# A change to a kernel

A Trainium2 kernel in raw Bass. Each change is traced through the code before it is run; then its result is given, and at the end why.

## The inputs

From the reference program:

~~~python
kernel_name = 'mk_flamingo_gated_d1_seqx_r4_ce8df3'
~~~

The reference program's inputs, by name, type and shape:

~~~text
x: float32 [4, 512, 512]
ctx_1024: float32 [4, 512, 256]
g_xattn: float32 [1]
g_ffn: float32 [1]
L0_xattn_in_proj_w: float32 [512, 256]
L0_xattn_conv_w: float32 [512, 4]
L0_xattn_conv_b: float32 [512]
L0_xattn_x_proj_w: float32 [48, 512]
L0_xattn_dt_proj_w: float32 [512, 16]
L0_xattn_dt_proj_b: float32 [512]
L0_xattn_A_log: float32 [512, 16]
L0_xattn_D: float32 [512]
L0_ffn_gate_w: float32 [16, 512]
L0_ffn_w13: float32 [16, 704, 512]
L0_ffn_w2: float32 [16, 512, 352]
L0_ffn_sw13: float32 [1408, 512]
L0_ffn_sw2: float32 [512, 704]
~~~

## The kernel

This version passes the check below. Parts that the changes do not touch are left out, as marked.

~~~python
from contextlib import ExitStack
import concourse.bass as bass
from concourse import mybir
F32 = mybir.dt.float32
F32R = mybir.dt.float32r
I32 = mybir.dt.int32
U32 = mybir.dt.uint32
ALU = mybir.AluOpType
ACT = mybir.ActivationFunctionType
AX = mybir.AxisListType
P = 128
NB, L, H = 4, 512, 512
DM, DI, DS, DR, DC = 256, 512, 16, 16, 4
J = DI // P
TC = L // P
KC = DM // P
E, TOPK, I = 16, 6, 352
# ... lines 18 to 25 left out
TT = TOKENS // P
# ... lines 27 to 31 left out
HALF = TT // 2
# ... lines 33 to 40 left out
PE_LEAD = {0: [("inproj", "pre", 0), ("inproj", "pre", 1), ("inproj", "pre", 2), ("inproj", "pre", 3), ("xproj", "pre", 0), ("xproj2", "pre", 0), ("inproj", "next", 0), ("dt", "pre", 0), ("dt", "pre", 1), ("dt", "pre", 2), ("dt", "pre", 3), ("bt", "pre", 0), ("dut", "pre", 0), ("dut", "pre", 1), ("dut", "pre", 2), ("dut", "pre", 3)]}
PE_FIRST = {0: [("inproj", "pre", 1)], 1: [("inproj", "pre", 2)], 2: [("inproj", "pre", 3)], 4: [("xproj", "pre", 0), ("xproj2", "pre", 0)],
            5: [("dt", "pre", 0)], 6: [("dt", "pre", 1), ("dt", "pre", 2)], 7: [("dt", "pre", 3)], 8: [("bt", "pre", 0)],
            9: [("inproj", "next", 0), ("inproj", "next", 1)], 10: [("inproj", "next", 2)], 11: [("inproj", "next", 3)], 12: [("dut", "pre", 0)],
            13: [("dut", "pre", 1)], 14: [("szt", "own", 0), ("dut", "pre", 2), ("szt", "own", 1), ("szt", "own", 2)],
            15: [("dut", "pre", 3), ("szt", "own", 3)]}
PE_SECOND = {0: [("xproj", "pre", 0), ("xproj2", "pre", 0)], 2: [("dt", "pre", 0), ("dt", "pre", 1)], 3: [("dt", "pre", 2)],
             5: [("dt", "pre", 3), ("bt", "pre", 0)], 7: [("inproj", "next", 0)],
             8: [("xlt", "epi", 0), ("inproj", "next", 1), ("xlt", "epi", 1), ("inproj", "next", 2)], 9: [("xlt", "epi", 2)],
             10: [("inproj", "next", 3), ("xlt", "epi", 3)], 11: [("gate", "epi", 0), ("dut", "pre", 0)], 12: [("gate2", "epi", 0)],
             13: [("dut", "pre", 1), ("szt", "own", 0)], 14: [("dut", "pre", 2), ("szt", "own", 1)],
             15: [("szt", "own", 2), ("dut", "pre", 3), ("szt", "own", 3)]}
PE_THIRD = {0: [("xproj", "pre", 0), ("xproj2", "pre", 0)], 1: [("dt", "pre", 0), ("dt", "pre", 1)], 3: [("dt", "pre", 2)], 5: [("dt", "pre", 3)],
            8: [("bt", "pre", 0), ("xlt", "epi", 0)],
            9: [("xlt", "epi", 1), ("xlt", "epi", 2), ("xlt", "epi", 3), ("gate", "epi", 0), ("dut", "pre", 0), ("gate2", "epi", 0)],
            12: [("dut", "pre", 1), ("szt", "own", 0), ("dut", "pre", 2), ("szt", "own", 1)], 13: [("szt", "own", 2), ("dut", "pre", 3)],
# ... lines 57 to 98 stand in the diff
            15: [("gate", "end", 1), ("match", "last", 0), ("gate", "end", 2), ("match", "last", 1)]}
POOL_LEAD = {0: [("delta", "pre", 0), ("delta", "pre", 1), ("delta", "pre", 2), ("du", "pre", 0), ("du", "pre", 1), ("delta", "pre", 3), ("du", "pre", 2), ("du", "pre", 3)]}
POOL_FIRST = {6: [("delta", "pre", 0)], 8: [("delta", "pre", 1), ("du", "pre", 0)], 11: [("delta", "pre", 2), ("du", "pre", 1), ("du", "pre", 2)],
              13: [("delta", "pre", 3)], 14: [("du", "pre", 3)]}
POOL_SECOND = {0: [("x2", "epi", 0), ("x2", "epi", 1)], 2: [("x2", "epi", 2)], 5: [("x2", "epi", 3)], 6: [("delta", "pre", 0), ("delta", "pre", 1)],
               7: [("delta", "pre", 2), ("delta", "pre", 3), ("du", "pre", 0)], 11: [("du", "pre", 1)], 12: [("du", "pre", 2)],
               14: [("du", "pre", 3)]}
POOL_THIRD = {0: [("x2", "epi", 0), ("x2", "epi", 1)], 1: [("x2", "epi", 2)], 2: [("x2", "epi", 3), ("delta", "pre", 0)], 5: [("delta", "pre", 1)],
              7: [("delta", "pre", 2)], 8: [("du", "pre", 0)], 9: [("delta", "pre", 3), ("du", "pre", 1)], 11: [("du", "pre", 2)],
              12: [("du", "pre", 3)]}
POOL_LAST = {2: [("x2", "epi", 0), ("x2", "epi", 1), ("x2", "epi", 2), ("x2", "epi", 3)]}
SP_LEAD = {0: [("load", "next", 0), ("xrow", "pre", 0), ("xproj", "pre", 0)]}
SP_FIRST = {0: [("load", "next", 0)], 6: [("xrow", "pre", 0)], 7: [("xproj", "pre", 0)]}
SP_SECOND = {0: [("load", "next", 0)], 2: [("xproj", "pre", 0)], 3: [("x2", "epi", 0)], 7: [("rows", "epi", 0), ("xrow", "pre", 0)]}
SP_THIRD = {2: [("xproj", "pre", 0)], 3: [("x2", "epi", 0)], 7: [("rows", "epi", 0), ("xrow", "pre", 0)], 12: [("weights", "late", 0)]}
SP_LAST = {3: [("x2", "epi", 0)], 6: [("rows", "epi", 0)], 9: [("weights", "late", 0)], 15: [("weights", "end", 0)]}
# ... lines 115 to 117 left out
ACT_WORK = by_run(ACT_LEAD, ACT_FIRST, ACT_SECOND, ACT_THIRD, ACT_LAST)
DVE_WORK = by_run(DVE_LEAD, DVE_FIRST, DVE_SECOND, DVE_THIRD, DVE_LAST)
POOL_WORK = by_run(POOL_LEAD, POOL_FIRST, POOL_SECOND, POOL_THIRD, POOL_LAST)
SP_WORK = by_run(SP_LEAD, SP_FIRST, SP_SECOND, SP_THIRD, SP_LAST)
def batch_steps(work, b):
    out = []
    for n in range(DS):
        if b >= 0:
            out.append(("step", b, n))
        for kind, whose, i in work[b].get(n, ()):
            q = {"pre": b + 1, "next": b + 2, "epi": b - 1, "late": b - 2, "end": b - 1, "last": b, "own": b, "both": b}[whose]
# ... lines 129 to 131 left out
def bank_order():
    out = {}
    for b in range(-1, NB):
        for kind, q, i in batch_steps(PE_WORK, b):
            if kind not in ("step", "gate2", "xproj2"):
# ... lines 137 to 140 left out
def use(kind, i, q):
    return ORDER[kind, i, q] % 2, ORDER[kind, i, q] // 2
def stage_a(eng, work, handlers, between=None):
    def run(b):
        for kind, q, i in batch_steps(work, b):
            if kind in handlers:
                handlers[kind](q, i)
    run(-1)
    if between:
        between()
    for b in range(NB):
        run(b)
def mamba_moe(nc, x, ctxT, g_x, g_f, inT, convw, convb, xpT, dtwT, dtb, alog, dvec,
# ... lines 154 to 156 left out
    c_d = nc.dram_tensor("c_rows", (NB, DS, L), F32, kind="Internal").ap()
# ... lines 158 to 161 left out
    with ExitStack() as ctx:
        def alloc(stack, name, shape, dt=F32):
            return stack.enter_context(nc.sbuf_tensor(name, shape, dt))
        def sem(name):
            return ctx.enter_context(nc.semaphore(name))
        banks = [ctx.enter_context(nc.psum_tensor(f"bank{i}", [P, 512], F32)) for i in range(8)]
        ysum, dbu, misc = banks[0:4], banks[4:6], banks[6:8]
# ... lines 169 to 181 left out
        rank = alloc(ctx, "rank", [P, E, TT])
# ... lines 183 to 194 left out
        sw = alloc(mem, "sw", [P, J, L])
# ... lines 196 to 214 left out
        delta, duT, u = (delta0, delta1), (duT0, duT1), (u0, u1)
        iota16 = alloc(mem, "iota16", [P, DS])
        cw = alloc(mem, "cw", [P, J, DC])
        cb = alloc(mem, "cb", [P, J])
        dtbias = alloc(mem, "dtbias", [P, J])
        dsk = alloc(mem, "dsk", [P, J])
        aneg = alloc(mem, "aneg", [P, J, DS])
        aexp = alloc(mem, "aexp", [P, J, DS])
# ... lines 223 to 237 left out
        nmr = alloc(mem, "nmr", [P, TC])
# ... lines 239 to 241 left out
        btn = alloc(mem, "btn", [P, TC, DS])
        btc = alloc(mem, "btc", [P, TC, DS])
# ... lines 244 to 293 left out
        xrow_in = sem("xrow_in")
        full = [sem("misc_full0"), sem("misc_full1")]
        gone = [sem("misc_gone0"), sem("misc_gone1")]
        stats_done = sem("stats_done")
        lnv_done = sem("lnv_done")
        lnv2_done = sem("lnv2_done")
        rstd_done = sem("rstd_done")
        nmr_done = sem("nmr_done")
        bst_done = sem("bst_done")
        conv_done = sem("conv_done")
        silu_done = sem("silu_done")
        siluz_done = sem("siluz_done")
# ... lines 306 to 312 stand in the diff
        sw_done = sem("sw_done")
        st_done = sem("st_done")
        delta_done = sem("delta_done")
        du_done = sem("du_done")
        btc_done = sem("btc_done")
        g_done = sem("g_done")
        turned = sem("turned")
        dA_done = sem("dA_done")
        scanned = sem("scanned")
        hc_done = sem("hc_done")
        summed = sem("summed")
        y_done = sem("y_done")
# ... lines 325 to 373 left out
        def at_least(eng, s, v):
            if isinstance(v, int) and v <= 0:
                return
            eng.wait_ge(s, v)
        waited = {e: sem(f"waited_{e}") for e in ("sp", "act", "dve", "pe", "pool")}
        def apart(eng, s, v, who):
            at_least(eng, s, v)
            if not isinstance(v, int):
                eng.sem_inc(waited[who], 1)
# ... lines 383 to 395 left out
        def of_first(stage, j, q):
            return ysum[j] if q == 0 else misc[use(stage, j, q)[0]]
        block = ctx.enter_context(nc.Block())
        @block.sync
        def _(sp):
            lead = [(inw, inT.rearrange("(k p) e -> p k e", p=P)), (cw, convw.rearrange("(j p) c -> p j c", p=P)),
                    (cb, convb.rearrange("(j p) -> p j", p=P))]
            consts = [(xpw, xpT.rearrange("(k p) m -> p k m", p=P)), (dtw, dtwT), (dtbias, dtb.rearrange("(j p) -> p j", p=P)),
# ... lines 404 to 415 left out
            def load(q, _):
                if q == 0:
                    return
                bank, m = use("inproj", 3, q - 1)
                sp.wait_ge(full[bank], m + 1)
# ... lines 421 to 427 left out
            def xproj(q, _):
                bank, m = use("xproj", 0, q)
                apart(sp, gone[bank], m + 1, "sp")
                sp.dma_start(c_d[bass.ds(q, 1)].rearrange("a n t -> (a n) t"), xd[CP:CP + DS, :]).then_inc(cd_stored, 16)
            def c_row(b, n):
                if n == 0:
                    apart(sp, cd_stored, 16 * (b + 1), "sp")
                apart(sp, hc_done, (b * DS + n - 3) * J, "sp")
                src = c_d[bass.ds(b, 1), n, :].rearrange("a t -> (a t)")
                sp.dma_start(crow[:, n % 4, :], src.partition_broadcast(P)).then_inc(crow_in[n % 4], 16)
            def step(b, n):
                if n + 3 < DS:
                    c_row(b, n + 3)
                elif b < NB - 1:
                    c_row(b + 1, n + 3 - DS)
                if b == NB - 1 and n == 2:
                    sp.wait_ge(dA_done, b * DS * J)
                    sp.wait_ge(g_done, b * DS)
                    sp.wait_ge(summed, (b - 1) * DS * J + J * J)
                    fetch(0)
                if b == NB - 1 and n == DS - 1:
                    bank, m = use("szt", 3, b)
                    sp.wait_ge(full[bank], m + 1)
                    for t in range(4):
                        x_load(t)
            def x2(b, _):
# ... lines 454 to 467 left out
            def fetch(e):
                at_least(sp, wl_done, e)
# ... lines 470 to 477 left out
            stage_a(sp, SP_WORK, {"load": load, "xrow": xrow_, "xproj": xproj, "step": step, "x2": x2, "rows": rows, "weights": weights}, first_rows)
            x2(NB - 1, 0)
# ... lines 480 to 494 left out
        def _(act):
# ... lines 496 to 503 left out
            def evacuate(stage, i, q, dst, cols, parts=P):
                bank, m = use(stage, i, q)
                apart(act, full[bank], m + 1, "act")
                nc.scalar.copy(dst, misc[bank][0:parts, 0:cols]).then_inc(gone[bank], 1)
            def rstd_(b, _):
                own = not (isinstance(b, int) and b == NB)
                before = not (isinstance(b, int) and b == 0)
                if own:
                    apart(act, stats_done, b + 1, "act")
                    nc.scalar.activation(lnv[:], bag[:, :, 1], ACT.Ln, bias=eps[:]).then_inc(lnv_done, 1)
                if before:
                    apart(act, bag2_done, b, "act")
                    nc.scalar.activation(lnv2[:], bag2[:, :, 1], ACT.Ln, bias=eps[:]).then_inc(lnv2_done, 1)
                if own:
# ... lines 518 to 522 left out
            def inproj(q, j):
                bank, m = use("inproj", j, q)
                act.wait_ge(full[bank], m + 1)
                if j == 0:
                    at_least(act, summed, (q - 2) * DS * J + J * J if q > 1 else 0)
                nc.scalar.activation(u[q % 2][:, j, :], of_first("inproj", j, q)[:], ACT.Copy, scale=cw[:, j, 3:4]).then_inc(tap_done, 1)
            def silu(q, _):
                for j in range(J):
                    bank, m = use("inproj", j, q)
                    act.wait_ge(gone[bank], m + 1)
                    uj = u[q % 2][:, j, :]
                    nc.scalar.activation(uj, uj, ACT.Silu, bias=cb[:, j:j + 1]).then_inc(silu_done, 1)
            def exp_and_ln(*_):
                act.preload_act_table_set(EXP_AND_LN)
            def siluz(b, _):
                apart(act, nmr_done, b + 1, "act")
                if b > 0:
                    bank, m = use("szt", 3, b - 1)
                    act.wait_ge(full[bank], m + 1)
                for j in range(J):
                    nc.scalar.activation(sz[:, j, :], xrow[:, bass.ds(b % 2, 1), j, :].rearrange("p a t -> p (a t)"),
                                         ACT.Silu, bias=nmr[:, j:j + 1], scale=rstd[:, j:j + 1]).then_inc(siluz_done, 1)
            def xproj(q, _):
                at_least(act, cd_stored, 16 * q)
                if not (isinstance(q, int) and q == 0):
                    bank, m = use("bt", 0, q - 1)
                    act.wait_ge(full[bank], m + 1)
                evacuate("xproj", 0, q, xd[:], L, XP)
                if q == 0:
                    setup()
            def bt(q, _):
                evacuate("bt", 0, q, btn[:].rearrange("p c n -> p (c n)"), TC * DS)
            def decay(q, j):
                bank, m = use("dt", j, q)
# ... lines 557 to 565 stand in the diff
                    at_least(act, xadd_done, TC * (q - 1))
                act.wait_ge(se_done, J * q + j + 1)
                nc.scalar.activation(du[:, j, :], sw[:, j, :], ACT.Ln, bias=one[:]).then_inc(sw_done, 1)
            def norm(b, _):
                act.wait_ge(nmr2_done, b + 1)
                act.wait_ge(rows_stored, 16 * (b + 1))
# ... lines 572 to 582 stand in the diff
                at_least(act, y_done, TC * (b - 1) + t + 1)
                nc.scalar.activation(szT[:, t, :], misc[bank][:], ACT.Copy, scale=tgx[:, 0:1]).then_inc(gone[bank], 1)
                act.sem_inc(szt_done, 1)
            def step(b, n):
                if n == 0:
                    bank, m = use("dut", 3, b)
                    act.wait_ge(gone[bank], m + 1)
                    at_least(act, g_done, DS * b)
                    nc.scalar.copy(btc[:], btn[:]).then_inc(btc_done, 1)
                    apart(act, btc_done, b + 1, "act")
                    bank, m = use("dut", 2, b)
                    apart(act, gone[bank], m + 1, "act")
                    apart(act, delta_done, J * (b + 1), "act")
                apart(act, turned, J * (b * DS + n - 1), "act")
                for t in range(TC - 1):
                    g = nc.scalar.activation(gt[:, n % 2, t, :], duT[b % 2][:, t, :],
                                             ACT.Copy, scale=btc[:, t, n:n + 1])
                g = nc.scalar.activation(bdiag[:, n % 2, :], ident[:], ACT.Copy, scale=btc[:, TC - 1, n:n + 1])
                g.then_inc(g_done, 1)
                if b == 0 and n == 0:
                    act.wait_ge(setup_dve, 2)
                for j in range(J):
                    at_least(act, scanned, (b * DS + n - 2) * J + j + 1)
                    nc.scalar.activation(dA[:, 4 * (n % 2) + j, :], delta[b % 2][:, j, :],
                                         ACT.Exp, scale=aneg[:, j, n:n + 1]).then_inc(dA_done, 1)
                if b == NB - 1 and n == 7:
                    act.wait_ge(delta_done, J * NB)
                    act.wait_ge(summed, (b - 1) * DS * J + J * J)
                    split_high(0, 0)
            def xlt(b, t):
                evacuate("xlt", t, b, xlT[:, t, :, :].rearrange("p k m -> p (k m)"), H)
            def gate(b, _):
                bank, m = use("gate", 0, b)
                act.wait_ge(gone[bank], m + 1)
                nc.scalar.activation(ex[:], lgs[:], ACT.Exp).then_inc(exp_done, 1)
            def split_high(e, t):
                mine = WCOLS if isinstance(e, int) else WCOLS - SHARE
                apart(act, raw_in, 16 * (e + 1), "act")
# ... lines 621 to 627 stand in the diff
                act.dma_start(wraw[:], wall[bass.ds(e, 1)].rearrange("a p c -> p (a c)")).then_inc(raw_in, 16)
            def x_high(t, s):
                act.wait_ge(xt_turned, t + 1)
                at_least(act, up_done, t - 1)
                nc.scalar.copy(xh[:, s, :], banks[4][:]).then_inc(xh_done, 1)
            def gate_up(t, s):
                act.wait_ge(up_done, t + 1)
                at_least(act, am_done, t - 1)
                nc.scalar.activation(sg[:, s, :], banks[2 * s][:, 0:I], ACT.Silu).then_inc(sg_done, 1)
            def a_high(t, s):
                act.wait_ge(am_turned, t + 1)
                at_least(act, down_done, t - 1)
                nc.scalar.copy(ah[:, s, :], banks[5][:, 0:IP]).then_inc(ah_done, 1)
            def y_out(t, slot):
# ... lines 642 to 644 left out
                nc.scalar.copy(ys[:, slot, :], banks[7][:]).then_inc(ys_done, 1)
# ... lines 646 to 649 left out
            def last_xlt(t):
                act.wait_ge(epi_full, t + 1)
                nc.scalar.copy(xlT[:, t, :, :].rearrange("p k m -> p (k m)"), banks[6][:]).then_inc(epi_gone, 1)
# ... lines 653 to 655 left out
            for t in range(1, PEELED):
# ... lines 657 to 666 left out
                if t == 2:
                    norm(NB - 1, 0)
# ... lines 669 to 697 left out
        def _(pool):
            def step(b, n):
                pool.wait_ge(crow_in[n % 4], 16 * (b * (DS // 4) + n // 4 + 1))
                for j in range(J):
                    i = (b * DS + n) * J + j
                    pool.wait_ge(scanned, i + 1)
                    at_least(pool, summed, i - 3)
                    nc.gpsimd.tensor_tensor(hc[:, j, :], hs[:, j, :], crow[:, n % 4, :], ALU.mult).then_inc(hc_done, 1)
                if b == NB - 1 and n >= 8:
                    if n == 8:
                        pool.wait_ge(wh_done, 2)
                        pool.wait_ge(delta_done, J * NB)
                        pool.wait_ge(cd_stored, 16 * NB)
                        pool.wait_ge(summed, b * DS * J + J * J)
                    low_piece(0, n - 8, 8)
            def low_piece(e, k, pieces):
                size, base = WCOLS // pieces, (e % 2) * 2 * WCOLS
                at = k * size
                low = nc.gpsimd.tensor_tensor(w[:, base + WCOLS + at:base + WCOLS + at + size], wraw[:, at:at + size],
                                              w[:, base + at:base + at + size], ALU.subtract)
                if k == pieces - 1:
                    low.then_inc(wl_done, 1)
            def x2_(b, t):
                pool.wait_ge(y_done, TC * b + t + 1)
# ... lines 722 to 728 stand in the diff
                pool.wait_ge(st_done, i + 1)
                nc.gpsimd.tensor_tensor(dj, dj, (st1, st2)[j % 2][:], ALU.subtract).then_inc(raised, 1)
            def du_(q, j):
                i = J * q + j
                pool.wait_ge(delta_done, i + 1)
                pool.wait_ge(silu_done, i + 1)
                nc.gpsimd.tensor_tensor(du[:, j, :], delta[q % 2][:, j, :], u[q % 2][:, j, :], ALU.mult).then_inc(du_done, 1)
            stage_a(pool, POOL_WORK, {"step": step, "x2": x2_, "delta": delta_, "du": du_})
            def split_low(e):
                at = (e % 2) * 2 * WCOLS
                apart(pool, wh_done, 2 * (e + 1), "pool")
                nc.gpsimd.tensor_tensor(columns(w, at + WCOLS, WCOLS), wraw[:], columns(w, at, WCOLS), ALU.subtract).then_inc(wl_done, 1)
# ... lines 741 to 749 left out
            def add(t, s):
# ... lines 751 to 754 left out
                pool.indirect_dma_start(out_rows, bass.IndirectOffsetOnAxis(ap=which, axis=0), ys[:, s, :], None,
                                        bounds_check=TOKENS - 1, oob_is_err=False, compute_op=ALU.add).then_inc(added[s], 16)
# ... lines 757 to 778 left out
            for t in range(NS):
                if t == NS - 3:
                    pool.wait_ge(wts_stored, 16 * NB)
                for late in FIRST_ROWS.get(t, ()):
                    gather(late, late % 4)
# ... lines 784 to 787 left out
                add(t, t % 4)
# ... lines 789 to 795 left out
            with pool.Fori(0, groups - 2) as i:
                for k in range(4):
# ... lines 798 to 801 left out
                    add(t, k)
            rest = tiles_but_12(pool) + 4
            for k in range(8):
# ... lines 805 to 808 left out
                add(rest + k, k % 4)
        @block.vector
        def _(dve):
# ... lines 812 to 826 left out
            def stats(q, _):
# ... lines 828 to 836 left out
            def nmr_(b, _):
                if b > 0:
                    dve.wait_ge(rstd2_done, b)
                    at_least(dve, norm_done, TC * (b - 1))
                    nc.vector.scalar_tensor_tensor(out=nmr2[:], in0=bag2[:, :, 0], scalar=-1.0, in1=rstd2[:],
                                                   op0=ALU.mult, op1=ALU.mult).then_inc(nmr2_done, 1)
                if b < NB:
                    dve.wait_ge(rstd_done, b + 1)
                    nc.vector.scalar_tensor_tensor(out=nmr[:], in0=bag[:, :, 0], scalar=-1.0, in1=rstd[:],
                                                   op0=ALU.mult, op1=ALU.mult).then_inc(nmr_done, 1)
            def inproj(q, j):
                bank, m = use("inproj", j, q)
                dve.wait_ge(tap_done, J * q + j + 1)
                uj = u[q % 2][:, j, :]
                for k in (2, 1, 0):
                    late = 3 - k
                    if late > 1:
                        dve.wait_ge(conv_done, 2 * (J * q + j) + late - 1)
                    nc.vector.scalar_tensor_tensor(out=uj[:, late:L], in0=of_first("inproj", j, q)[:, 0:L - late], scalar=cw[:, j, k:k + 1],
# ... lines 856 to 861 stand in the diff
                at_least(dve, raised, 2 * (i - 1))
                nc.vector.tensor_scalar((st1, st2)[j % 2][:], sw[:, j, :], 1.0, -1.0, ALU.add, ALU.add).then_inc(st_done, 1)
            def delta_(q, j):
                i, dj = J * q + j, delta[q % 2][:, j, :]
                dve.wait_ge(sw_done, i + 1)
                dve.wait_ge(raised, 2 * (i + 1))
                nc.vector.tensor_tensor(dj, dj, du[:, j, :], ALU.add).then_inc(delta_done, 1)
            def step(b, n):
                for j in range(J):
                    i = (b * DS + n) * J + j
                    dve.wait_ge(dA_done, i + 1)
                    dve.wait_ge(turned, i + 1)
                    at_least(dve, hc_done, i - 3)
                    nc.vector.tensor_tensor_scan(hs[:, j, :], dA[:, 4 * (n % 2) + j, :], dbu[j % 2][:], 0.0,
                                                 ALU.mult, ALU.add).then_inc(scanned, 1)
            def y_(b, _):
                if b == NB - 1:
                    bank, m = use("szt", 3, b)
                else:
                    bank, m = use("dut", 3, b + 1)
                dve.wait_ge(full[bank], m + 1)
                bank, m = use("szt", 3, b)
                dve.wait_ge(gone[bank], m + 1)
                dve.wait_ge(summed, (b + 1) * DS * J)
# ... lines 886 to 890 left out
            def stats2(b, _):
# ... lines 892 to 895 left out
            def gate(b, part):
# ... lines 897 to 903 left out
                if part == 0:
                    bank, m = (0, 0) if last else use("gate", 0, b)
                    at = banks[6] if last else misc[bank]
# ... lines 907 to 909 left out
                    else:
                        dve.wait_ge(full[bank], m + 1)
                    chained(nc.vector.tensor_reduce(mx[:], logits, AX.X, ALU.max))
                    nc.vector.tensor_tensor(lgs[:], logits, mx[:].unsqueeze(2).to_broadcast([P, TC, E]),
                                            ALU.subtract).then_inc(epi_gone if last else gone[bank], 1)
# ... lines 915 to 920 left out
                chained(nc.vector.tensor_reduce(sm[:], ex[:], AX.X, ALU.add))
# ... lines 922 to 931 left out
            def gate_late(b, chained):
# ... lines 933 to 936 left out
                chained(nc.vector.tensor_reduce(chosen, eq[:], AX.X, ALU.add))
                chained(nc.vector.tensor_tensor(sc[:], chosen, sc[:], ALU.mult))
                chained(nc.vector.tensor_reduce(s6[:], m8[:, :, 0:TOPK], AX.X, ALU.add))
                chained(nc.vector.tensor_scalar(s6[:], s6[:], 1e-20, None, ALU.add))
                chained(nc.vector.reciprocal(r6[:], s6[:]))
                chained(nc.vector.tensor_scalar(r6g[:], r6[:], tgf[:, 0:1], None, ALU.mult))
                at_least(dve, wts_stored, 16 * b)
# ... lines 944 to 949 left out
            def rank_tokens(part, counts, done, value):
# ... lines 951 to 953 left out
                own, sums = rank[:, :, at:at + HALF], upto[:, :, at:at + HALF]
                if part == 0:
                    chained(nc.vector.memset(rank[:], 0.0))
                chained(nc.vector.tensor_copy(own, total))
                chained(nc.vector.tensor_tensor_scan(upto[:].rearrange("p e c -> p (e c)"), reset[:].rearrange("p e c -> p (e c)"),
                                                     rank[:].rearrange("p e c -> p (e c)"), 0.0, ALU.mult, ALU.add))
                chained(nc.vector.tensor_tensor(place[:], sums, own, ALU.subtract))
                nc.vector.tensor_tensor(ranki[:], place[:], before, ALU.add).then_inc(done, 1)
# ... lines 962 to 964 left out
            def place_tokens():
                chained(nc.vector.tensor_scalar(highi[:], ranki[:], 7, None, ALU.arith_shift_right))
                chained(nc.vector.tensor_scalar(lowi[:], ranki[:], P - 1, None, ALU.bitwise_and))
                chained(nc.vector.scalar_tensor_tensor(out=place[:], in0=lowi[:], scalar=float(NR), in1=highi[:], op0=ALU.mult, op1=ALU.add))
                chained(nc.vector.tensor_tensor(place[:], place[:], first_e[:].unsqueeze(2).to_broadcast([P, E, HALF]), ALU.add))
            def match_choices(q):
                mine = place[:, :, q % 2 * TC:(q % 2 + 1) * TC].rearrange("p e c -> p c e")
                chained(nc.vector.tensor_tensor(eqb[:], choice[:, q * TC:(q + 1) * TC].unsqueeze(3).to_broadcast([P, TC, TOPK, E]),
                                                iotab[:].unsqueeze(1).unsqueeze(1).to_broadcast([P, TC, TOPK, E]), ALU.is_equal))
                chained(nc.vector.tensor_tensor(eqb[:], eqb[:], mine.unsqueeze(2).to_broadcast([P, TC, TOPK, E]), ALU.mult))
                chained(nc.vector.tensor_reduce(posf[:], eqb[:], AX.X, ALU.add))
                nc.vector.tensor_copy(posi[:, q * TC * TOPK:(q + 1) * TC * TOPK].rearrange("p (k c) -> p c k", c=TC),
                                      posf[:]).then_inc(pos_ready, 1)
            def rank_early(b, _):
                bank, m = use("count", 0, b)
                dve.wait_ge(plan_in, 16 * N_PLAN)
                dve.wait_ge(full[bank], m + 1)
                rank_tokens(0, misc[bank], gone[bank], m + 1)
# ... lines 983 to 989 stand in the diff
                chained(nc.vector.tensor_copy(count_e[:], upto[:, :, TT - 1]))
                chained(nc.vector.tensor_tensor(over[:], count_e[:].unsqueeze(2).to_broadcast([P, E, TT]),
                                                steps[:].unsqueeze(1).to_broadcast([P, E, TT]), ALU.is_gt))
                chained(nc.vector.tensor_reduce(tiles_e[:], over[:], AX.X, ALU.add))
                chained(nc.vector.tensor_scalar(tiles_e[:], tiles_e[:], 1.0, None, ALU.max))
                chained(nc.vector.tensor_tensor_scan(end_e[:], one_e[:], tiles_e[:], float(NS), ALU.mult, ALU.add))
                chained(nc.vector.tensor_scalar(lasti[:], end_e[:, E - 1:E], 3.0, None, ALU.add))
                chained(nc.vector.tensor_scalar(fours[:, 0:1], lasti[:], 2, None, ALU.arith_shift_right))
                chained(nc.vector.tensor_scalar(fours[:, 1:2], fours[:, 0:1], 4.0, -12.0, ALU.mult, ALU.add))
                chained(nc.vector.tensor_scalar(fours[:, 0:1], fours[:, 0:1], -float(NS // 4), None, ALU.add))
            def number_experts():
                chained(nc.vector.tensor_tensor(past[:], tileno[:, 0, :].unsqueeze(2).to_broadcast([P, NT, E - 1]),
                                                end_e[:, 0:E - 1].unsqueeze(1).to_broadcast([P, NT, E - 1]), ALU.is_ge))
                chained(nc.vector.tensor_reduce(slot[:], past[:], AX.X, ALU.add))
            def number_tiles():
                chained(nc.vector.tensor_tensor(past[:], past[:], tiles_e[:, 0:E - 1].unsqueeze(1).to_broadcast([P, NT, E - 1]), ALU.mult))
                chained(nc.vector.tensor_reduce(begin[:], past[:], AX.X, ALU.add))
                chained(nc.vector.tensor_tensor(begin[:], tileno[:, 0, :], begin[:], ALU.subtract))
                chained(nc.vector.scalar_tensor_tensor(out=column[:], in0=slot[:], scalar=float(TT), in1=begin[:], op0=ALU.mult, op1=ALU.add))
                chained(nc.vector.tensor_scalar(meta[:, 4, :], column[:], float(-NS), 0.0, ALU.add, ALU.max))
            def fill_table():
                chained(nc.vector.tensor_tensor(slot[:], slot[:], tileno[:, 1, :], ALU.add))
                chained(nc.vector.tensor_scalar(meta[:, 0, :], slot[:], 1.0, None, ALU.add))
# ... lines 1013 to 1020 left out
                nc.vector.scalar_tensor_tensor(out=meta[:, 2, :], in0=slot[:], scalar=1.0, in1=fresh[:],
                                               op0=ALU.add, op1=ALU.mult).then_inc(meta_ready, 1)
            def x_low(t, s):
                dve.wait_ge(xh_done, t + 1)
                at_least(dve, up_done, t - 1)
                nc.vector.tensor_tensor(xl[:, s, :], banks[4][:], xh[:, s, :], ALU.subtract).then_inc(xl_done, 1)
            def take_weight(t, s4, m=None):
# ... lines 1028 to 1032 left out
                at_least(dve, am_done, t - 1)
# ... lines 1034 to 1041 left out
            def multiply(t, s):
                dve.wait_ge(sg_done, t + 1)
                dve.wait_ge(cc_done, t + 1)
                at_least(dve, am_turned, t - 1)
                nc.vector.scalar_tensor_tensor(out=am[:, s, 0:I], in0=sg[:, s, :], scalar=cc[:, s:s + 1],
                                               in1=banks[1 + 2 * s][:, 0:I], op0=ALU.mult, op1=ALU.mult).then_inc(am_done, 1)
            def a_low(t, s):
                dve.wait_ge(ah_done, t + 1)
                at_least(dve, down_done, t - 1)
# ... lines 1051 to 1067 left out
            def tile(t, s4, gathers=False, adds=False, m=None):
# ... lines 1069 to 1071 left out
                if isinstance(t, int) and t < NS:
                    for late in FIRST_ROWS.get(t, ()):
                        gather_ids(late, late % 4)
# ... lines 1075 to 1082 left out
            y_(NB - 1, 0)
# ... lines 1084 to 1088 left out
            stats2(NB - 1, 0)
            dve.wait_ge(pad_done, 1)
            multiply(0, 0)
            for t in range(1, PEELED):
# ... lines 1093 to 1103 left out
                if 6 <= t < 9:
                    gate(NB - 1, t - 6)
# ... lines 1106 to 1139 left out
        def _(pe):
            pe.wait_ge(lead_in, 16 * N_LEAD)
            def claim(stage, i, q, own=False):
                bank, m = use(stage, i, q)
                if not own:
                    at_least(pe, gone[bank], m)
                return misc[bank], full[bank]
            def inproj(q, j):
                pe.wait_ge(ctx_in, 16 * (q + 1))
                _, done = claim("inproj", j, q, q == 0)
                for k in range(KC):
                    mm = nc.tensor.matmul(of_first("inproj", j, q)[:], inw[:, k, j * P:(j + 1) * P], ctxt[:, k, :], start=k == 0, stop=k == KC - 1)
# ... lines 1152 to 1160 left out
            def xproj(q, _):
                bank, _ = claim("xproj", 0, q)
                project(q, bank, range(0, J // 2))
            def xproj2(q, _):
                bank, _ = use("xproj", 0, q)
                project(q, misc[bank], range(J // 2, J)).then_inc(full[bank], 1)
            def dt(q, j):
                if j == 0:
                    xb, xm = use("xproj", 0, q)
                    pe.wait_ge(gone[xb], xm + 1)
                _, done = claim("dt", j, q, q == 0)
                if q == 0:
                    pe.wait_ge(gone[use("inproj", j, 0)[0]], use("inproj", j, 0)[1] + 1)
                nc.tensor.matmul(of_first("dt", j, q)[:], dtw[:, j * P:(j + 1) * P], xd[DTP:DTP + DR, :], start=True, stop=True).then_inc(done, 1)
            def bt(q, _):
                bank, done = claim("bt", 0, q)
                if not (isinstance(q, int) and q == 0):
                    apart(pe, btc_done, q, "pe")
                for t in range(TC):
                    mm = nc.tensor.transpose(bank[:, t * DS:(t + 1) * DS], xd[BP:BP + DS, t * P:(t + 1) * P], ident[BP:BP + DS, BP:BP + DS])
                mm.then_inc(done, 1)
            def dut(q, j):
                pe.wait_ge(du_done, J * q + j + 1)
                bank, done = claim("dut", j, q)
                for t in range(TC):
                    mm = nc.tensor.transpose(bank[:, t * P:(t + 1) * P], du[:, j, t * P:(t + 1) * P], ident[:])
                mm.then_inc(done, 1)
# ... lines 1188 to 1191 left out
            def add_product(b, n, j):
                cols = slice(j * P, (j + 1) * P)
                if n == 0 and j == 0:
                    at_least(pe, y_done, TC * b)
# ... lines 1196 to 1198 left out
                pe.wait_ge(hc_done, (b * DS + n) * J + j + 1)
                for t in range(TC):
                    mm = nc.tensor.matmul(ysum[t][:, cols], hc[:, j, t * P:(t + 1) * P], ident[:], start=n == 0 and j == 0, stop=n == DS - 1,
                                          is_transpose=True, skip_group_check=True)
                mm.then_inc(summed, 1)
            def step(b, n):
                before = (b, n - 1) if n else None if isinstance(b, int) and b == 0 else (b - 1, DS - 1)
                pe.wait_ge(g_done, b * DS + n + 1)
                for j in range(J):
                    at_least(pe, scanned, (b * DS + n) * J + j - 1)
                    for t in range(TC):
                        if t < TC - 1:
                            mm = nc.tensor.transpose(dbu[j % 2][:, t * P:(t + 1) * P], gt[:, n % 2, t, j * P:(j + 1) * P], ident[:])
                        else:
                            mm = nc.tensor.matmul(dbu[j % 2][:, t * P:(t + 1) * P], duT[b % 2][:, t, j * P:(j + 1) * P],
# ... lines 1214 to 1217 left out
            def szt(b, t):
                pe.wait_ge(siluz_done, J * (b + 1))
                bank, done = claim("szt", t, b)
# ... lines 1221 to 1223 left out
            def xlt(b, t):
                pe.wait_ge(norm_done, TC * b + t + 1)
                bank, done = claim("xlt", t, b)
# ... lines 1227 to 1229 left out
            def gate(b, _):
                xb, xm = use("xlt", 3, b)
                pe.wait_ge(gone[xb], xm + 1)
                bank, _ = claim("gate", 0, b)
                gate_tiles(bank, 0)
            def gate2(b, _):
                bank, m = use("gate", 0, b)
                gate_tiles(misc[bank], TC // 2).then_inc(full[bank], 1)
# ... lines 1238 to 1252 left out
            stage_a(pe, PE_WORK, {"xproj2": xproj2, "count": count, "inproj": inproj, "xproj": xproj, "bt": bt, "dt": dt, "dut": dut, "step": step,
                                 "szt": szt, "xlt": xlt, "gate": gate, "gate2": gate2})
            def last_xlt(t):
                pe.wait_ge(norm_done, TC * (NB - 1) + t + 1)
                if t == 0:
                    pe.wait_ge(gone[0], ENDS[0])
# ... lines 1259 to 1270 left out
            def turn_x(t, s, m=None):
                rows_in(pe, t, s, m, "pe")
                if isinstance(t, int) and t == 0:
                    pe.wait_ge(scanned, NB * DS * J - 1)
                at_least(pe, xl_done, t)
# ... lines 1276 to 1278 left out
            def up(t, s, chunks, off):
                gate_bank, up_bank = banks[2 * s], banks[1 + 2 * s]
                if chunks[0] == 0:
                    pe.wait_ge(xl_done, t + 1)
                    at_least(pe, am_done, t - 1)
# ... lines 1284 to 1291 left out
            def turn_a(t, s):
                pe.wait_ge(am_done, t + 1)
                at_least(pe, al_done, t)
# ... lines 1295 to 1297 left out
            def down(t, s, off):
                pe.wait_ge(al_done, t + 1)
                at_least(pe, ys_done, t)
                if isinstance(t, int) and t == 0:
                    pe.wait_ge(gone[1], ENDS[1])
# ... lines 1303 to 1322 left out
            for j in range(J - 1):
                add_product(NB - 1, DS - 1, j)
            turn_x(0, 0)
            add_product(NB - 1, DS - 1, J - 1)
# ... lines 1327 to 1356 left out
def kernel(**inputs):
# ... lines 1358 to 1365 left out
    xpT[:, BP:BP + DS] = xp[DR:DR + DS].T
    xpT[:, CP:CP + DS] = xp[DR + DS:].T
# ... lines 1368 to 1379 left out
    arrays = {
# ... lines 1381 to 1384 left out
        "ident_d": np.eye(P, dtype=np.float32), "iota_d": np.tile(np.arange(DS, dtype=np.float32), (P, 1)),
# ... lines 1386 to 1396 left out
~~~

## The check

Each version is built for the chip and then run in the instruction-level simulator with its race detector on. The run must end, and the outputs must be finite and agree with the reference within bounds. A version can fail by a data race, a semaphore race, a deadlock, NaN or inf, wrong values, a read of memory that it has not written, or a refusal by the build. The simulator fills memory that was never written with NaN and refuses most reads of bytes that still belong to an earlier tile.

## Change 1, to the kernel above

~~~diff
--- before.py
+++ after.py
@@ -57,42 +57,45 @@
             14: [("szt", "own", 3)]}
 PE_LAST = {4: [("xlt", "epi", 0), ("xlt", "epi", 1)], 8: [("xlt", "epi", 2), ("xlt", "epi", 3)], 9: [("szt", "own", 0), ("gate", "epi", 0)],
            11: [("szt", "own", 1), ("gate2", "epi", 0)], 12: [("szt", "own", 2)], 13: [("count", "last", 0), ("szt", "own", 3)]}
-ACT_LEAD = {0: [("inproj", "pre", 0), ("inproj", "pre", 1), ("inproj", "pre", 2), ("inproj", "pre", 3), ("silu", "pre", 0), ("xproj", "pre", 0), ("inproj", "next", 0), ("decay", "pre", 0), ("decay", "pre", 1), ("decay", "pre", 2), ("softplus", "pre", 0), ("decay", "pre", 3), ("softplus", "pre", 1), ("bt", "pre", 0), ("softplus", "pre", 2), ("softplus", "pre", 3), ("dut", "pre", 0), ("dut", "pre", 1), ("dut", "pre", 2), ("dut", "pre", 3)]}
+ACT_LEAD = {0: [("inproj", "pre", 0), ("inproj", "pre", 1), ("inproj", "pre", 2), ("inproj", "pre", 3), ("silu", "pre", 0), ("xproj", "pre", 0), ("inproj", "next", 0), ("decay", "pre", 0), ("decay", "pre", 1), ("decay", "pre", 2), ("softplus", "pre", 0), ("decay", "pre", 3), ("softplus", "pre", 1), ("bt", "pre", 0), ("softplus", "pre", 2), ("softplus", "pre", 3)]}
 ACT_FIRST = {1: [("inproj", "pre", 1)], 2: [("inproj", "pre", 2)], 4: [("inproj", "pre", 3)],
              5: [("rstd", "both", 0), ("silu", "pre", 0), ("table", "pre", 0)], 6: [("xproj", "pre", 0)],
              7: [("decay", "pre", 0), ("decay", "pre", 1), ("decay", "pre", 2)],
              9: [("decay", "pre", 3), ("softplus", "pre", 0), ("bt", "pre", 0), ("softplus", "pre", 1), ("softplus", "pre", 2), ("inproj", "next", 0), ("inproj", "next", 1)],
              11: [("inproj", "next", 2)], 12: [("inproj", "next", 3)], 13: [("silu", "next", 0), ("siluz", "own", 0), ("table", "own", 0)],
-             14: [("dut", "pre", 0), ("dut", "pre", 1), ("softplus", "pre", 3), ("szt", "own", 0), ("dut", "pre", 2)],
-             15: [("szt", "own", 1), ("szt", "own", 2), ("dut", "pre", 3), ("szt", "own", 3)]}
+             14: [("softplus", "pre", 3), ("szt", "own", 0)], 15: [("szt", "own", 1), ("szt", "own", 2), ("szt", "own", 3)]}
 ACT_SECOND = {1: [("xproj", "pre", 0)], 4: [("decay", "pre", 0), ("decay", "pre", 1), ("decay", "pre", 2)], 7: [("decay", "pre", 3)],
               8: [("softplus", "pre", 0), ("softplus", "pre", 1), ("rstd", "both", 0), ("inproj", "next", 0), ("bt", "pre", 0)],
               9: [("norm", "epi", 0), ("inproj", "next", 1), ("softplus", "pre", 2), ("xlt", "epi", 0), ("xlt", "epi", 1), ("inproj", "next", 2), ("softplus", "pre", 3)],
               10: [("xlt", "epi", 2)], 11: [("inproj", "next", 3)],
-              12: [("xlt", "epi", 3), ("silu", "next", 0), ("siluz", "own", 0), ("table", "own", 0), ("dut", "pre", 0)],
-              14: [("szt", "own", 0), ("dut", "pre", 1)],
-              15: [("szt", "own", 1), ("dut", "pre", 2), ("szt", "own", 2), ("dut", "pre", 3), ("gate", "epi", 0), ("szt", "own", 3)]}
+              12: [("xlt", "epi", 3), ("silu", "next", 0), ("siluz", "own", 0), ("table", "own", 0)], 14: [("szt", "own", 0)],
+              15: [("szt", "own", 1), ("szt", "own", 2), ("gate", "epi", 0), ("szt", "own", 3)]}
 ACT_THIRD = {2: [("xproj", "pre", 0)], 3: [("decay", "pre", 0)], 4: [("decay", "pre", 1), ("softplus", "pre", 0)], 5: [("decay", "pre", 2)],
              6: [("rstd", "both", 0)], 7: [("softplus", "pre", 1), ("softplus", "pre", 2)], 9: [("norm", "epi", 0), ("decay", "pre", 3)],
              10: [("xlt", "epi", 0), ("bt", "pre", 0), ("softplus", "pre", 3), ("xlt", "epi", 1), ("xlt", "epi", 2), ("xlt", "epi", 3), ("siluz", "own", 0), ("table", "own", 0)],
-             11: [("dut", "pre", 0)], 13: [("gate", "epi", 0), ("dut", "pre", 1), ("szt", "own", 0), ("szt", "own", 1), ("dut", "pre", 2)],
-             14: [("dut", "pre", 3)], 15: [("szt", "own", 2), ("szt", "own", 3)]}
+             13: [("gate", "epi", 0), ("szt", "own", 0), ("szt", "own", 1)], 15: [("szt", "own", 2), ("szt", "own", 3)]}
 ACT_LAST = {5: [("rstd", "both", 0), ("norm", "epi", 0)], 6: [("xlt", "epi", 0)], 8: [("xlt", "epi", 1)],
             9: [("siluz", "own", 0), ("table", "own", 0), ("xlt", "epi", 2), ("xlt", "epi", 3), ("szt", "own", 0)],
             13: [("szt", "own", 1), ("szt", "own", 2), ("gate", "epi", 0)], 14: [("szt", "own", 3)]}
-DVE_LEAD = {0: [("inproj", "pre", 0), ("inproj", "pre", 1), ("inproj", "pre", 2), ("inproj", "pre", 3), ("inproj", "next", 0), ("excess", "pre", 0), ("excess", "pre", 1), ("excess", "pre", 2), ("stats", "pre", 0), ("delta", "pre", 0), ("excess", "pre", 3), ("delta", "pre", 1), ("delta", "pre", 2), ("delta", "pre", 3)]}
+DVE_LEAD = {0: [("inproj", "pre", 0), ("inproj", "pre", 1), ("inproj", "pre", 2), ("inproj", "pre", 3), ("inproj", "next", 0), ("floor", "pre", 0), ("excess", "pre", 0), ("floor", "pre", 1), ("excess", "pre", 1), ("floor", "pre", 2), ("excess", "pre", 2), ("stats", "pre", 0), ("delta", "pre", 0), ("floor", "pre", 3), ("excess", "pre", 3), ("delta", "pre", 1), ("delta", "pre", 2), ("delta", "pre", 3), ("dut", "pre", 0), ("dut", "pre", 1), ("dut", "pre", 2), ("dut", "pre", 3)]}
 DVE_FIRST = {1: [("inproj", "pre", 1)], 2: [("inproj", "pre", 2)], 4: [("inproj", "pre", 3)], 6: [("excess", "pre", 0), ("excess", "pre", 1)],
-             9: [("delta", "pre", 0), ("inproj", "next", 0), ("inproj", "next", 1)], 10: [("excess", "pre", 2), ("nmr", "both", 0)],
+             7: [("floor", "pre", 0), ("floor", "pre", 1), ("floor", "pre", 2)],
+             9: [("floor", "pre", 3), ("delta", "pre", 0), ("inproj", "next", 0), ("inproj", "next", 1)],
+             10: [("excess", "pre", 2), ("nmr", "both", 0)],
              11: [("inproj", "next", 2), ("delta", "pre", 1), ("inproj", "next", 3), ("delta", "pre", 2)], 12: [("excess", "pre", 3)],
-             14: [("delta", "pre", 3)], 15: [("stats", "pre", 0)]}
-DVE_SECOND = {0: [("y", "epi", 0)], 2: [("x2", "epi", 0)], 3: [("excess", "pre", 0)], 5: [("x2", "epi", 1)], 6: [("x2", "epi", 2), ("x2", "epi", 3)],
-              7: [("excess", "pre", 1), ("excess", "pre", 2), ("stats2", "epi", 0), ("nmr", "both", 0), ("excess", "pre", 3), ("inproj", "next", 0)],
+             14: [("delta", "pre", 3), ("dut", "pre", 0), ("dut", "pre", 1), ("dut", "pre", 2)], 15: [("stats", "pre", 0), ("dut", "pre", 3)]}
+DVE_SECOND = {0: [("y", "epi", 0)], 2: [("x2", "epi", 0)], 3: [("excess", "pre", 0)],
+              4: [("floor", "pre", 0), ("floor", "pre", 1), ("floor", "pre", 2)], 5: [("x2", "epi", 1)], 6: [("x2", "epi", 2), ("x2", "epi", 3)],
+              7: [("floor", "pre", 3), ("excess", "pre", 1), ("excess", "pre", 2), ("stats2", "epi", 0), ("nmr", "both", 0), ("excess", "pre", 3), ("inproj", "next", 0)],
               8: [("delta", "pre", 0), ("inproj", "next", 1)], 9: [("inproj", "next", 2)], 10: [("inproj", "next", 3)], 11: [("delta", "pre", 1)],
-              12: [("delta", "pre", 2), ("gate", "epi", 0), ("delta", "pre", 3)], 15: [("stats", "pre", 0)]}
-DVE_THIRD = {0: [("y", "epi", 0)], 2: [("x2", "epi", 0), ("x2", "epi", 1), ("excess", "pre", 0)],
-             4: [("excess", "pre", 1), ("x2", "epi", 2), ("x2", "epi", 3), ("stats2", "epi", 0), ("delta", "pre", 0)], 5: [("excess", "pre", 2)],
-             6: [("nmr", "both", 0)], 8: [("gate", "late", 1), ("delta", "pre", 1), ("excess", "pre", 3)],
-             9: [("delta", "pre", 2), ("gate", "late", 2)], 10: [("gate", "epi", 0)], 12: [("stats", "pre", 0), ("delta", "pre", 3)]}
+              12: [("delta", "pre", 2), ("gate", "epi", 0), ("delta", "pre", 3), ("dut", "pre", 0)], 14: [("dut", "pre", 1)],
+              15: [("stats", "pre", 0), ("dut", "pre", 2), ("dut", "pre", 3)]}
+DVE_THIRD = {0: [("y", "epi", 0)], 2: [("x2", "epi", 0), ("x2", "epi", 1), ("excess", "pre", 0)], 3: [("floor", "pre", 0)],
+             4: [("floor", "pre", 1), ("excess", "pre", 1), ("x2", "epi", 2), ("x2", "epi", 3), ("stats2", "epi", 0), ("delta", "pre", 0)],
+             5: [("floor", "pre", 2), ("excess", "pre", 2)], 6: [("nmr", "both", 0)],
+             8: [("gate", "late", 1), ("delta", "pre", 1), ("excess", "pre", 3)], 9: [("floor", "pre", 3), ("delta", "pre", 2), ("gate", "late", 2)],
+             10: [("gate", "epi", 0)], 11: [("dut", "pre", 0)], 12: [("stats", "pre", 0), ("delta", "pre", 3)],
+             13: [("dut", "pre", 1), ("dut", "pre", 2)], 14: [("dut", "pre", 3)]}
 DVE_LAST = {0: [("y", "epi", 0)],
             3: [("x2", "epi", 0), ("x2", "epi", 1), ("x2", "epi", 2), ("x2", "epi", 3), ("stats2", "epi", 0), ("nmr", "both", 0)],
             7: [("gate", "late", 1)], 9: [("gate", "late", 2)], 11: [("gate", "epi", 0)], 13: [("rank", "last", 0)],
@@ -306,7 +309,7 @@
         cd_stored = sem("cd_stored")
         crow_in = [sem(f"crow_in{i}") for i in range(4)]
         tap_done = sem("tap_done")
-        floor_done = sem("floor_done")
+        abs_done = sem("abs_done")
         raised = sem("raised")
         nmr2_done = sem("nmr2_done")
         se_done = sem("se_done")
@@ -557,9 +560,8 @@
                 if j == 0:
                     at_least(act, delta_done, J * q)
                 act.wait_ge(full[bank], m + 1)
-                nc.scalar.activation(delta[q % 2][:, j, :], of_first("dt", j, q)[:], ACT.Relu, bias=dtbias[:, j:j + 1]).then_inc(floor_done, 1)
-                nc.scalar.activation(sw[:, j, :], of_first("dt", j, q)[:], ACT.Abs, bias=dtbias[:, j:j + 1]).then_inc(gone[bank], 1)
-                act.wait_ge(gone[bank], m + 1)
+                nc.scalar.activation(sw[:, j, :], of_first("dt", j, q)[:], ACT.Abs, bias=dtbias[:, j:j + 1]).then_inc(abs_done, 1)
+                act.wait_ge(abs_done, J * q + j + 1)
                 nc.scalar.activation(sw[:, j, :], sw[:, j, :], ACT.Exp, scale=-1.0).then_inc(se_done, 1)
             def softplus(q, j):
                 if j == 0:
@@ -572,11 +574,6 @@
                 for t in range(TC):
                     nc.scalar.activation(rowb[:, t, 0:H], xrow[:, b % 2, t, :], ACT.Identity, bias=nmr2[:, t:t + 1],
                                          scale=rstd2[:, t:t + 1]).then_inc(norm_done, 1)
-            def dut(q, j):
-                bank, m = use("dut", j, q)
-                apart(act, full[bank], m + 1, "act")
-                nc.scalar.copy(duT[q % 2][:, :, j * P:(j + 1) * P],
-                               misc[bank][:].rearrange("p (c t) -> p c t", t=P)).then_inc(gone[bank], 1)
             def szt(b, t):
                 bank, m = use("szt", t, b)
                 act.wait_ge(full[bank], m + 1)
@@ -621,7 +618,7 @@
                 apart(act, down_done, t, "act")
                 nc.scalar.copy(columns(w, (e % 2) * 2 * WCOLS, mine), wraw[:, 0:mine]).then_inc(wh_done, 2 if mine == WCOLS else 1)
             stage_a(act, ACT_WORK, {"table": exp_and_ln, "rstd": rstd_, "inproj": inproj, "silu": silu, "siluz": siluz, "xproj": xproj, "bt": bt,
-                                    "decay": decay, "softplus": softplus, "norm": norm, "dut": dut, "szt": szt, "step": step,
+                                    "decay": decay, "softplus": softplus, "norm": norm, "szt": szt, "step": step,
                                     "xlt": xlt, "gate": gate})
             def fetch(e):
                 act.wait_ge(wl_done, e)
@@ -722,7 +719,8 @@
                 nc.gpsimd.tensor_tensor(xrow[:, b % 2, t, :], y[:, t, :], xrow[:, b % 2, t, :], ALU.add).then_inc(xadd_done, 1)
             def delta_(q, j):
                 i, dj = J * q + j, delta[q % 2][:, j, :]
-                pool.wait_ge(floor_done, i + 1)
+                bank, m = use("dt", j, q)
+                pool.wait_ge(gone[bank], m + 1)
                 pool.wait_ge(se_done, i + 1)
                 nc.gpsimd.tensor_tensor(dj, dj, sw[:, j, :], ALU.add).then_inc(raised, 1)
                 pool.wait_ge(raised, 2 * i + 1)
@@ -856,6 +854,20 @@
                                                    in1=uj[:, late:L], op0=ALU.mult, op1=ALU.add).then_inc(conv_done if k else gone[bank], 1)
             def row(a, q, j):
                 return a[:, bass.ds(q % 2, 1), j, :].rearrange("p a t -> p (a t)")
+            def floor(q, j):
+                bank, m = use("dt", j, q)
+                dve.wait_ge(abs_done, J * q + j + 1)
+                if j == 0:
+                    at_least(dve, dA_done, DS * J * (q - 1))
+                nc.vector.tensor_scalar(delta[q % 2][:, j, :], of_first("dt", j, q)[:], dtbias[:, j:j + 1], 0.0, ALU.add,
+                                        ALU.max).then_inc(gone[bank], 1)
+            def dut(q, j):
+                bank, m = use("dut", j, q)
+                dve.wait_ge(full[bank], m + 1)
+                if j == 0:
+                    at_least(dve, g_done, DS * (q - 1))
+                nc.vector.tensor_copy(duT[q % 2][:, :, j * P:(j + 1) * P],
+                                      misc[bank][:].rearrange("p (c t) -> p c t", t=P)).then_inc(gone[bank], 1)
             def excess(q, j):
                 i = J * q + j
                 dve.wait_ge(se_done, i + 1)
@@ -983,7 +995,7 @@
                 place_tokens()
             def match_early(b, q):
                 match_choices(q)
-            stage_a(dve, DVE_WORK, {"rank": rank_early, "match": match_early, "stats": stats, "inproj": inproj, "excess": excess, "delta": delta_, "step": step, "y": y_,
+            stage_a(dve, DVE_WORK, {"rank": rank_early, "match": match_early, "stats": stats, "inproj": inproj, "excess": excess, "floor": floor, "dut": dut, "delta": delta_, "step": step, "y": y_,
                                     "x2": x2_, "nmr": nmr_, "stats2": stats2, "gate": gate}, setup)
             def count_tiles():
                 chained(nc.vector.memset(one_e[:], 1.0))
~~~

### Trace

1. Hunks in diff order.
   - ACT tables: `dut` entries are removed; `decay` keeps its places (ACT_FIRST key 7).
   - DVE tables: `floor` and `dut` entries are added.
   - `floor_done` is renamed `abs_done`.
   - `decay`: the Relu is dropped; Abs increments `abs_done` instead of `gone[bank]`; Exp waits for `abs_done`.
   - ACT `dut` and its handler entry are removed.
   - Pool `delta_`: waits for `gone[bank]` of dt instead of `floor_done`.
   - DVE gains `floor` (reads the dt bank and `dtbias`, writes `delta`, increments `gone`), `dut` (reads misc, writes `duT`, increments `gone`) and their handler entries.

2. `floor` operands. The instruction has one PSUM tensor input, a [P,1] SBUF scalar, an immediate and an SBUF fp32 output. The Trainium skill's PSUM page allows VectorE one tensor input from PSUM, so this is legal. `dtbias` is already read by ACT's Abs, and `dve.wait_ge(abs_done, J * q + j + 1)` puts the DVE read after that instruction. The same wait separates Abs and `floor` on one bank, so the two engines do not collide there.

3. Does Exp in place on `sw` still follow Abs? `act.wait_ge(abs_done, J * q + j + 1)` counts one increment per (q, j): 1 for (0,0), 6 for (1,1), 16 for (3,3). Only Abs increments it, so each value has one meaning. The overwrite of `sw` for a new q is held by `at_least(act, delta_done, J * q)`, which counts DVE adds that wait for both `sw_done` and `raised`. Closed.

4. Overwriting `delta[q % 2]` from DVE. For q=2 the old readers are ACT's Exp of batch 0, 64 increments of `dA_done`; `floor` waits for 64 at j=0. Pool's `du_` reads of q=0 precede them, since ACT step(0,0) waits for the dut banks, which PE fills after `du_done`. Closed by `at_least(dve, dA_done, DS * J * (q - 1))`.

5. `duT` from DVE. For q=2, `g_done` must reach 16, which covers ACT's reads for batch 0. PE's own reads of the last slice come earlier on PE than the dut transposes, and `full[bank]` follows those; the TensorE page states that matmuls complete in program order. On the reading side, ACT step n=0 waits for `gone` of dut 3 and of dut 2. In PE_FIRST these sit at relative uses 6 and 3, so both banks are covered, and dut 0 and 1 come earlier on the same banks. Closed.

6. Lead run, q=0. PE's uses run inproj 0–3, xproj, inproj next 0, dt 0–3, bt, dut 0–3. dt is `own` and does not claim. DVE executes inproj next 0, floor 0, excess 0, floor 1, excess 1, floor 2, excess 2, stats 0, delta 0, floor 3. Excess 2 needs `raised` 2, from Pool delta 0, which needs floor 0 and st 1; both are earlier. Pool du 1 needs `delta_done` 2, which comes after DVE excess 3, and that needs `raised` 4 from Pool delta 1. The transposes of bt and dut claim banks whose floors are already placed. The lead run finishes.

7. Run b=0, q=1. Here dt claims: `claim("dt", j, q, q == 0)` leads to `at_least(pe, gone[bank], m)`. PE_FIRST has `5: dt 0`, `6: dt 1, dt 2`, `7: dt 3`. The numbering lines 137 to 140 are left out, but `use` gives `ORDER % 2` and `ORDER // 2`. The printed loop skips only step, gate2 and xproj2, so dt 0, dt 1, dt 2 are consecutive uses. Counting from 15 uses in the lead: inproj 1 is 15, inproj 2 is 16, inproj 3 is 17, xproj 18, dt 0 is 19, dt 1 is 20, dt 2 is 21. So dt 0 is bank 1 with m=9 and dt 2 is bank 1 with m=10. dt 2 must see `gone[1]` ≥ 10, whose tenth increment is that of dt 0.

8. Who makes that increment now, and when? Abs no longer does; only `floor(1, 0)` on DVE increments it. DVE_FIRST places it at `7: [("floor", "pre", 0), ...]`. `batch_steps` appends `("step", b, n)` before the extras of n, so on DVE `floor(1, 0)` stands after step(0,7).

9. Can DVE finish step(0,7) while PE stands in the extras of n=6? Step(0,7) at j=0 has i=28 and executes `dve.wait_ge(turned, 29)`. Each PE step writes `dbu` for its own (b, n): it waits for `g_done` ≥ b*DS+n+1 and indexes `gt[:, n % 2, ...]`. The lines with the increment of `turned` (1214 to 1217) are left out, but the scan reads `dbu` for index i and ACT's wait on `turned` counts J per step. PE steps 0 to 6 therefore give 28, and the 29th belongs to PE step(0,7). On PE that step follows the extras of n=6, including the blocked dt 2.

10. The cycle: PE dt(1,2) waits for `gone[1]` = 10; that needs DVE `floor(1,0)`, which stands behind DVE step(0,7); that needs `turned` = 29 from PE step(0,7), which stands behind dt(1,2). Could ACT break it? ACT step(0,7) needs `turned` only up to 24 and `scanned` up to steps 5, so ACT reaches decay 0 in its n=7 extras and posts `abs_done` 5 and `se_done` 5. In the former code Abs there posted `gone[1]`, which is why PE went on. Now ACT's progress does not post it. DVE's own n=6 extras, excess 0 and 1, need only `se_done`: excess 1 needs decay 1, and PE has issued dt 1. So DVE does reach step(0,7) and stops there.

11. A cross-check of the placement rule: PE inproj 3 at n=2 needs inproj 1's bank, posted by DVE at n=1; PE inproj next 2 at n=10 needs DVE's next 0 at n=9. Those DVE keys are not above the PE keys. The floor key 7 against PE key 6 is.

12. Remaining places. In run b=1, PE_SECOND has dt 2 at n=3 and DVE_SECOND floor 0 at n=4, the same cycle. In run b=2, PE_THIRD has dt 2 at 3 with floor 0 at 3, and dt 3 at 5 with floor 1 at 4; both are placed in time. Pool's new wait on `gone` sits behind the same floors and does not stop earlier than the cycle.

13. Weighing: the buffer orders in steps 2 to 6 close. The cycle of step 10 does not depend on timing, since every queue is in program order, and it arises in batch 0 before any output. The forecast is that PE, DVE and the engines behind them stop for ever around step 7 of the first batch.

Verdict before the run: it deadlocks (chance of passing: 4 in 100).

### Result

The version deadlocked.

~~~text
DeadlockException: Deadlock detected!
simulate(): machine quiescent with 21 timeline(s) still parked — deadlock:
  core 0 I-106: parked on SemWait { wait: SyncWait { sync_type: semaphore, id: 138, ant_name: Some("hc_done"), wait_mode: sem_ge_imm, wait_value: Some(32), wait_reg: None }, receive_overhead_ns: 0 }
  core 0 I-2487: parked on SemWait { wait: SyncWait { sync_type: semaphore, id: 109, ant_name: Some("misc_gone1"), wait_mode: sem_ge_imm, wait_value: Some(10), wait_reg: None }, receive_overhead_ns: 8 }
  core 0 I-5172: parked on SemWait { wait: SyncWait { sync_type: semaphore, id: 135, ant_name: Some("turned"), wait_mode: sem_ge_imm, wait_value: Some(29), wait_reg: None }, receive_overhead_ns: 11 }
  core 0 I-598: parked on SemWait { wait: SyncWait { sync_type: semaphore, id: 107, ant_name: Some("misc_full1"), wait_mode: sem_ge_imm, wait_value: Some(11), wait_reg: None }, receive_overhead_ns: 8 }
[cut]
~~~

## Trying a fix

Step 10: `misc_gone1` 10 is PE's `dt` 2, `turned` 29 DVE's step 7, `misc_full1` 11 ACT's `decay` 2. Each release must precede DVE's next step, so DVE keys may not exceed PE's. `DVE_SECOND` floor 0, and `DVE_THIRD` floor 3 and dut 1, slip too.

~~~diff
--- before.py
+++ after.py
@@ -79,12 +79,12 @@
             13: [("szt", "own", 1), ("szt", "own", 2), ("gate", "epi", 0)], 14: [("szt", "own", 3)]}
 DVE_LEAD = {0: [("inproj", "pre", 0), ("inproj", "pre", 1), ("inproj", "pre", 2), ("inproj", "pre", 3), ("inproj", "next", 0), ("floor", "pre", 0), ("excess", "pre", 0), ("floor", "pre", 1), ("excess", "pre", 1), ("floor", "pre", 2), ("excess", "pre", 2), ("stats", "pre", 0), ("delta", "pre", 0), ("floor", "pre", 3), ("excess", "pre", 3), ("delta", "pre", 1), ("delta", "pre", 2), ("delta", "pre", 3), ("dut", "pre", 0), ("dut", "pre", 1), ("dut", "pre", 2), ("dut", "pre", 3)]}
-DVE_FIRST = {1: [("inproj", "pre", 1)], 2: [("inproj", "pre", 2)], 4: [("inproj", "pre", 3)], 6: [("excess", "pre", 0), ("excess", "pre", 1)],
-             7: [("floor", "pre", 0), ("floor", "pre", 1), ("floor", "pre", 2)],
+DVE_FIRST = {1: [("inproj", "pre", 1)], 2: [("inproj", "pre", 2)], 4: [("inproj", "pre", 3)], 6: [("floor", "pre", 0), ("excess", "pre", 0), ("excess", "pre", 1)],
+             7: [("floor", "pre", 1), ("floor", "pre", 2)],
              9: [("floor", "pre", 3), ("delta", "pre", 0), ("inproj", "next", 0), ("inproj", "next", 1)],
              10: [("excess", "pre", 2), ("nmr", "both", 0)],
              11: [("inproj", "next", 2), ("delta", "pre", 1), ("inproj", "next", 3), ("delta", "pre", 2)], 12: [("excess", "pre", 3)],
              14: [("delta", "pre", 3), ("dut", "pre", 0), ("dut", "pre", 1), ("dut", "pre", 2)], 15: [("stats", "pre", 0), ("dut", "pre", 3)]}
-DVE_SECOND = {0: [("y", "epi", 0)], 2: [("x2", "epi", 0)], 3: [("excess", "pre", 0)],
-              4: [("floor", "pre", 0), ("floor", "pre", 1), ("floor", "pre", 2)], 5: [("x2", "epi", 1)], 6: [("x2", "epi", 2), ("x2", "epi", 3)],
+DVE_SECOND = {0: [("y", "epi", 0)], 2: [("x2", "epi", 0)], 3: [("floor", "pre", 0), ("excess", "pre", 0)],
+              4: [("floor", "pre", 1), ("floor", "pre", 2)], 5: [("x2", "epi", 1)], 6: [("x2", "epi", 2), ("x2", "epi", 3)],
               7: [("floor", "pre", 3), ("excess", "pre", 1), ("excess", "pre", 2), ("stats2", "epi", 0), ("nmr", "both", 0), ("excess", "pre", 3), ("inproj", "next", 0)],
               8: [("delta", "pre", 0), ("inproj", "next", 1)], 9: [("inproj", "next", 2)], 10: [("inproj", "next", 3)], 11: [("delta", "pre", 1)],
@@ -94,7 +94,7 @@
              4: [("floor", "pre", 1), ("excess", "pre", 1), ("x2", "epi", 2), ("x2", "epi", 3), ("stats2", "epi", 0), ("delta", "pre", 0)],
              5: [("floor", "pre", 2), ("excess", "pre", 2)], 6: [("nmr", "both", 0)],
-             8: [("gate", "late", 1), ("delta", "pre", 1), ("excess", "pre", 3)], 9: [("floor", "pre", 3), ("delta", "pre", 2), ("gate", "late", 2)],
-             10: [("gate", "epi", 0)], 11: [("dut", "pre", 0)], 12: [("stats", "pre", 0), ("delta", "pre", 3)],
-             13: [("dut", "pre", 1), ("dut", "pre", 2)], 14: [("dut", "pre", 3)]}
+             8: [("gate", "late", 1), ("delta", "pre", 1), ("floor", "pre", 3), ("excess", "pre", 3)], 9: [("delta", "pre", 2), ("gate", "late", 2)],
+             10: [("gate", "epi", 0)], 11: [("dut", "pre", 0)], 12: [("stats", "pre", 0), ("delta", "pre", 3), ("dut", "pre", 1)],
+             13: [("dut", "pre", 2)], 14: [("dut", "pre", 3)]}
 DVE_LAST = {0: [("y", "epi", 0)],
             3: [("x2", "epi", 0), ("x2", "epi", 1), ("x2", "epi", 2), ("x2", "epi", 3), ("stats2", "epi", 0), ("nmr", "both", 0)],
~~~

Floor 0 needs only ACT's decay one step ahead, which the excess beside it already awaits. In the third run `xlt` 0 at PE key 8 takes floor 3's bank, and `dut` 2 at key 12 takes dut 1's; both releases now stand at those keys. A recount of every bank use finds no other late release. The risk is a wait inside the left-out `stats` or `gate` lines, or a race that the deadlock hid; the printed waits order the buffers. Chance of passing: 86 in 100.

The patched version passed the check.

The run confirms the earlier releases; no run tested the `DVE_SECOND` or `DVE_THIRD` hunk alone, and no chip ran it. For the floors and duts, "DVE keys may not exceed PE's" is to be held against PE's next claim of the same bank, not against the entry that fills it: floor 0 at 6 follows dt 0 at 5. "Floor 0 needs only ACT's decay" leaves out its `dA_done` wait, 64 for q=2, but DVE's own steps have already waited for more. The patch cures the cycle and gives up only later places for four entries.

## Why change 1 failed

In the passing kernel, Abs on ACT posted `gone[bank]`; ACT's step 7 needs scans only through step 5, so that release did not stand behind DVE's step 7.

The rule comes from the code: a bank's release must not stand behind a step that needs the claiming queue to have passed the claim. The order is fixed within each queue, so a chip would hang too (not run).

The trace in hindsight. Steps 7 to 10 decided it; their counts agree with the message.

Step 10 is false where it says excess 0 and 1 "need only `se_done`": they also wait for `raised` 6 and 8, which the lead's four Pool deltas supply.

Step 6 falls short where it says "bt and dut claim banks whose floors are already placed": only bt and dut 0 follow dt uses (dt 2, dt 3); dut 1 follows bt, dut 2 and 3 follow dut 0 and 1.

Step 12's b=1 cycle follows from the tables and was not run alone; the patched version moves floor 0 to key 3. Step 12 stopped short in b=2: xlt 0 at 8 stood against floor 3 at 9, and dut 2 at 12 against dut 1 at 13. The patched version moves those releases to 8 and 12.

Steps 7 and 9 rested on the left-out numbering and `turned` lines, which the message bears out.

To carry over. When the release of a shared PSUM bank moves to another engine's queue, number the bank uses and check, for every batch table, that the release stands before any step of that queue which needs the claiming engine to go on past the claim.
